# A change to a kernel

A Trainium2 kernel in raw Bass for eight cores. Each change is traced through the code before it is run; then its result is given, and at the end why.

## The inputs

From the reference program:

~~~python
kernel_name = 'mk_seq_preln_d1_jaxref_1024_38ab86'
~~~

The reference program's inputs, by name, type and shape, before any split over the cores:

~~~text
L0_attn_x: float32 [4, 4096, 1024]
L0_attn_log_A: float32 [1024, 64]
L0_attn_B_param: float32 [1024, 64]
L0_attn_C_param: float32 [1024, 64]
L0_attn_D_param: float32 [1024]
L0_attn_log_dt: float32 [1024]
L0_attn_ln_gamma: float32 [1024]
L0_attn_ln_beta: float32 [1024]
L0_attn_W_out: float32 [1024, 1024]
L0_attn_b_out: float32 [1024]
L0_ffn_gate_w: float32 [16, 1024]
L0_ffn_gate_b: float32 [16]
L0_ffn_We1: float32 [16, 1024, 512]
L0_ffn_be1: float32 [16, 512]
L0_ffn_We2: float32 [16, 512, 1024]
L0_ffn_be2: float32 [16, 1024]
L0_ffn_We3: float32 [16, 1024, 512]
L0_ffn_be3: float32 [16, 512]
L0_ffn_ws1: float32 [1024, 1024]
L0_ffn_bs1: float32 [1024]
L0_ffn_ws2: float32 [1024, 1024]
L0_ffn_bs2: float32 [1024]
L0_ffn_ws3: float32 [1024, 1024]
L0_ffn_bs3: float32 [1024]
~~~

## The kernel

This version passes the check below. Parts that the changes do not touch are left out, as marked.

~~~python
import numpy as np
from contextlib import ExitStack
import concourse.bass as bass
import concourse.mybir as mybir
from concourse.bass_utils import run_bass_kernel_spmd
F32 = mybir.dt.float32
I32 = mybir.dt.int32
AF = mybir.ActivationFunctionType
ALU = mybir.AluOpType
AXX = mybir.AxisListType.X
D, N, Q, TOK = 1024, 64, 128, 2048
NT = TOK // 128
NB = 64
EPS = 1e-5
NE, IC = 16, 512
NSLOT = 40
NRUN = 27
NID = 96
W1C, W2C = 9216, 5120
SKIP = 4096.0
E2S = 132
S_SUM, S_SQ, S_MU, S_V1, S_S, S_NB, S_Q1, S_MR = 0, 32, 64, 96, 128, 160, 192, 208
S_SUM3, S_SQ3, S_MU3, S_R33 = 224, 240, 256, 272
S_T0, S_T1, S_T2 = 288, 320, 352
LNB = ((0, 2), (2, 6), (6, 12), (12, 20), (20, 28), (28, 32))
RT_OR, RT_SC, RT_T, RT_S1, RT_S2, RT_SEL = 0, 256, 512, 768, 1024, 1280
RT_MX, RT_SM, RT_RS, RT_GS, RT_RK, RT_GT = 1536, 1552, 1568, 1584, 1648, 1712
RT_PT, RT_CA, RT_CB = 1792, 2304, 2688
RT_NBK, RT_IA, RT_IB, RT_BASE, RT_PF = 3072, 3088, 3120, 3152, 3168
RT_EID, RT_EQ, RT_CM, RT_C48 = 0, 128, 3296, 3200
NCONST = 14
BASE = 16512
class Seq:
    def __init__(self, sem):
        self.sem = sem
        self.n = 0
    def up(self):
        self.n += 1
        return self.sem
def sorted_id(j):
    return (j % 3) * NRUN + j // 3
def build_nc():
    nc = bass.Bass("TRN2", target_bir_lowering=False)
    def ain(name, shape):
        return nc.dram_tensor(name, shape, F32, kind="ExternalInput").ap()
    def internal(name, shape):
        return nc.dram_tensor(name, shape, F32, kind="Internal").ap()
# ... lines 48 to 53 left out
    wc1a = ain("wc1a", [NE * 128, 4096]); wc1b = ain("wc1b", [NE * 128, W1C - 4096]); wc2 = ain("wc2", [NE * 128, W2C])
    ws1 = ain("ws1", [D, D]); ws2 = ain("ws2", [D, D]); ws3 = ain("ws3", [D, D])
    eye = ain("eye", [128, 128]); mk = ain("mk", [128, 128])
    io = ain("io", [128, E2S]);
# ... lines 58 to 64 left out
    out = nc.dram_tensor("out", [TOK, D], F32, kind="ExternalOutput").ap()
    lad = internal("lad", [128, 512])
    ytd = internal("ytd", [D, TOK])
    xb1d = internal("xb1d", [TOK, D])
    xfd = internal("xfd", [TOK, D])
    partd = internal("partd", [TOK, D])
    xt3d = internal("xt3d", [128, 4096])
    xsd = internal("xsd", [NSLOT * 128, D])
    ysd = internal("ysd", [NSLOT * 128, D])
    with ExitStack() as stack:
        def at(name, off, cols, dt=F32):
            return nc.alloc_sbuf_tensor_at(name, [128, cols], dt, offset=BASE + 4 * off)
        def sem(name):
            return stack.enter_context(nc.semaphore(name))
        U = at("U", 0, 32768)
        GAM = at("GAM", 36864, 1024); BET = at("BET", 37888, 1024); JNK = at("JNK", 38912, 1024)
        GW = at("GW", 39936, 1024)
        P1A = at("P1A", 40960, 512); P1T = at("P1T", 41472, 512); P1B = at("P1B", 41984, 512)
        P1C = at("P1C", 42496, 512); P2A = at("P2A", 43008, 512); P2T = at("P2T", 43520, 512)
        MB = [at("MB%d" % i, 32768 + 3072 * i, 3072) for i in range(2)]
        E2 = [at("E2%d" % i, 38912 + 1056 * i, 1056) for i in range(2)]
        GP = [at("GP%d" % i, 41024 + 1024 * i, 1024) for i in range(4)]
        LAB = [at("LAB%d" % i, 45120 + 1024 * i, 1024) for i in range(2)]
        SEV = at("SEV", 47168, 256); STT = at("STT", 47424, 256)
        CF = [at("CF%d" % i, 47680 + 256 * i, 256) for i in range(2)]
        HB = [at("HB%d" % i, 48192 + 264 * i, 264) for i in range(2)]
        YST = [at("YST%d" % i, 48720 + 512 * i, 512) for i in range(2)]
        LA = at("LA", 49744, 512); CB = at("CB", 50256, 512); A128 = at("A128", 50768, 512)
        MK = at("MK", 51280, 128); IO = at("IO", 51408, E2S)
        JB = at("JB", 51576, 1); FLC = at("FLC", 51584, 1)
        KE = at("KE", 51592, 128); KGB = at("KGB", 51720, NE); bcol = at("bcol", 51736, 32)
        gwT = at("gwT", 51768, 256); STA = at("STA", 52024, 416); LTS = at("LTS", 52440, 128)
        ONE = at("ONE", 52568, 128); I48 = at("I48", 52712, 48)
        ERV = at("ERV", 52760, 16); PCL = at("PCL", 52776, 1); IDX = at("IDX", 51280, NID, I32); K32 = at("K32", 51544, 32)
        POS = at("POS", 52832, 32, I32); WTS = at("WTS", 52864, 32); DCL = at("DCL", 52896, 8)
        ZB = at("ZB", 52904, 256)
        XT = [at("XT%d" % i, 16384 + 4096 * i, 4096) for i in range(4)]
        XF = [at("XF%d" % i, 40960 + 1024 * i, 1024) for i in range(2)]
        XB1 = [at("XB1%d" % i, 43008 + 1024 * i, 1024) for i in range(2)]
        XL = [at("XL%d" % i, 45056 + 1024 * i, 1024) for i in range(3)]
        BO = at("BO", 48128, 1024); BS2 = at("BS2", 49152, 1024)
        WS1 = at("WS1", 32768, 8192); WS3 = [at("WS3%d" % i, 4096 * i, 4096) for i in range(2)]
        WS2 = at("WS2", 8192, 8192)
        HTS = at("HTS", 41984, 4096); SIL = at("SIL", 46080, 1024); ZST = at("ZST", 47104, 2048)
        XFB = at("XFB", 49152, 2048); RT = at("RT", 47104, 4096); LG = at("LG", 50432, 512)
        X1 = [at("X1a", 16384, W1C), at("X1b", 32768, W1C), at("X1c", 5120, W1C)]
        X2 = [at("X2a", 25600, W2C), at("X2b", 0, W2C), at("X2c", 41984, W2C)]
        XTE = at("XTE", 30720, 1024)
        XS = [at("XS0", 31744, 1024), at("XS1", 49152, 1024)]
        YB = [at("YB0", 50176, 1024), at("YB1", 47104, 1024)]
        T1E = at("T1E", 48128, 512); SLE = at("SLE", 48640, 512)
        HE = at("HE", 14336, 512); HTE = at("HTE", 14848, 512)
        XT3 = at("XT3", 5120, 4096)
        V1 = [at("V1a", 20480, 4096), at("V1b", 9216, 4096)]
        V3 = [at("V3a", 32768, 4096), at("V3b", 16384, 4096)]
        V2 = [at("V2a", 25600, 4096), at("V2b", 41984, 4096)]
        H2 = at("H2", 36864, 4096); SIL2 = at("SIL2", 48128, 1024)
        G1 = [at("G1a", 0, 1024), at("G1b", 1024, 1024), at("G1c", 2048, 1024)]
        G2 = [at("G2a", 3072, 1024), at("G2b", 4096, 1024), at("G2c", 40960, 1024)]
        PT = [at("PTa", 15360, 1024), at("PTb", 30720, 1024), at("PTc", 31744, 1024)]
        ACC = [at("ACC0", 13312, 1024), at("ACC1", 46080, 1024), at("ACC2", 29696, 1024),
               at("ACC3", 24576, 1024)]
        OST = [at("OST0", 47104, 1024), at("OST1", 50176, 1024)]
        PS = [stack.enter_context(nc.psum_tensor("ps%d" % i, [128, 512], F32))
              for i in range(4)]
        PY = [stack.enter_context(nc.psum_tensor("py%d" % i, [128, 1024], F32))
              for i in range(2)]
        def bank(i):
            return PS[i][:, :] if i < 4 else PY[(i - 4) // 2][:, (i % 2) * 512:(i % 2) * 512 + 512]
        ld_const = sem("ld_const"); ld_p1 = sem("ld_p1"); ld_gam = sem("ld_gam")
        ld_x = [sem("ld_x%d" % i) for i in range(len(LNB))]
        st_lad = sem("st_lad"); ld_lab = [sem("ld_lab%d" % i) for i in range(2)]
        st_y = [sem("st_y%d" % i) for i in range(2)]; st_zero = sem("st_zero")
# ... lines 138 to 149 left out
        ld_e2 = [sem("ld_e2%d" % i) for i in range(3)]
        ld_xs = [sem("ld_xs%d" % i) for i in range(2)]
        st_ys = [sem("st_ys%d" % i) for i in range(2)]
        ld_v13 = [sem("ld_v13a"), sem("ld_v13b")]; ld_v2 = [sem("ld_v2a"), sem("ld_v2b")]
        ld_g = [sem("ld_g%d" % i) for i in range(3)]
        ld_pt = [sem("ld_pt%d" % i) for i in range(3)]
# ... lines 156 to 176 left out
        t_xe = sem("t_xe"); s_xe = sem("s_xe"); t_l1 = sem("t_l1"); v_t1 = sem("v_t1")
        s_sl = sem("s_sl"); v_t3 = sem("v_t3"); v_he = sem("v_he"); t_he = sem("t_he")
        s_he = sem("s_he"); t_l2 = sem("t_l2"); v_ye = sem("v_ye")
        v_ga = sem("v_ga"); v_cb = sem("v_cb")
# ... lines 181 to 183 left out
        def x_src(j):
            src = xo if j < NT else xg
            return src[(j % NT) * 128:(j % NT + 1) * 128, :]
        def u_tile(j):
            c = NT + j if j < NT else j - NT
            return U[:, c * 1024:c * 1024 + 1024]
        def batch_of(j):
            return max(k for k in range(len(LNB)) if LNB[k][0] <= j)
        def wot_block(dcc, h):
            o = (dcc * 2 + h) * 1024
            return U[:, o:o + 512]
        def yg_block(tt, dcc):
            return bass.AP(U, dcc * 2048 + 512 + 256 * (tt % 2), [[32768, 128], [1024, 2], [1, 256]])
        def yg_tile(tt, dcc, k):
            o = (dcc * 2 + k // 2) * 1024 + 512 + 256 * (tt % 2) + (k % 2) * 128
            return U[:, o:o + 128]
        def block_rows(ten, j):
            i = sorted_id(j)
            return ten[i * 64:(i + 1) * 64, :]
        def side(i):
            return slice(64 * i, 64 * i + 64)
        def half_buf(ten, j):
            return ten[:, (j % 2) * 1024:(j % 2) * 1024 + 1024]
        def rows(ten, j):
            return ten[j * 128:(j + 1) * 128, :]
        @block.tensor
        def pe_program(t):
            def tr(dst, src, ident, first, last):
                return t.matmul(dst, src, ident, is_transpose=True, start=first, stop=last,
                                skip_group_check=True)
# ... lines 214 to 218 left out
            def kernels(b):
# ... lines 220 to 222 left out
                for g in range(4):
                    for nh in range(2):
                        k = 2 * g + nh
                        for q in range(4):
                            r = slice(32 * q, 32 * q + 32)
                            past = E2[b % 2][r, k * E2S:k * E2S + 128]
                            ins = t.matmul(PS[q][:, g * 128:g * 128 + 128], past,
# ... lines 230 to 246 left out
            def across(b):
                t.wait_ge(v_sc, b + 1)
                for g in range(4):
                    for nh in range(2):
                        k = 2 * g + nh
                        o = (g // 2) * 512 + (g % 2) * 192
                        for q in range(4):
                            r = slice(32 * q, 32 * q + 32)
                            ins = t.matmul(PY[b % 2][r, o:o + 128],
                                           HB[b % 2][r, 7 + k * 32:39 + k * 32],
# ... lines 257 to 271 left out
            def by_features(j):
                t.wait_ge(v_xf, j + 1)
                if j > 0:
                    t.wait_ge(s_xt, j)
                for hb in range(2):
                    for k in range(4):
                        o = (hb * 4 + k) * 128
                        ins = tr(bank(6 + hb)[:, k * 128:(k + 1) * 128], XF[j % 2][:, o:o + 128], KE[:, :],
                                 k == 0, k == 3)
                ins.then_inc(t_xt, 1)
            def direct(tt, dcc):
                n = tt * 8 + dcc
                if n >= 2:
                    t.wait_ge(v_yd, n - 1)
                for k in range(4):
                    o = (NT + tt * 4 + k) * 1024 + dcc * 128
                    ins = tr(bank(4 + n % 2)[:, k * 128:(k + 1) * 128], U[:, o:o + 128], KE[:, :],
                             k == 0, k == 3)
                ins.then_inc(t_ut, 1)
# ... lines 291 to 309 left out
            def up1(u):
                g, ic = u // 8, u % 8
                for dcc in range(8):
                    w0 = dcc * 1024 + ic * 128
                    t.matmul(PS[u % 2][:, :], WS1[:, w0:w0 + 128], XT[g][:, dcc * 512:dcc * 512 + 512],
                             start=dcc == 0, stop=dcc == 7, skip_group_check=True)
            def up3(u):
                g, ic = u // 8, u % 8
                for dcc in range(8):
                    w3 = dcc * 512 + (ic % 4) * 128
                    ins = t.matmul(PS[2 + u % 2][:, :], WS3[ic // 4][:, w3:w3 + 128],
                                   XT[g][:, dcc * 512:dcc * 512 + 512], start=dcc == 0,
                                   stop=dcc == 7, skip_group_check=True)
                ins.then_inc(t_hs, 1)
# ... lines 324 to 373 left out
                            ins = t.matmul(bank(4 + 2 * (n % 2) + h),
                                           HTS[:, ic * 512 + k * 128:ic * 512 + k * 128 + 128],
                                           WS2[:, ic * 1024 + h * 512:ic * 1024 + h * 512 + 512],
                                           start=ic == 0, stop=ic == 7, skip_group_check=True)
                    ins.then_inc(t_zs, 1)
            def rows_by_features(s):
                t.wait_ge(ld_xs[s % 2], 32 * (s // 2 + 1))
                if s == 0:
                    t.wait_ge(v_hs, 24)
                else:
                    t.wait_ge(s_xe, 2 * s)
                for hb in range(2):
                    for k in range(4):
                        o = hb * 512 + k * 128
                        ins = tr(PS[hb][:, k * 128:(k + 1) * 128], XS[s % 2][:, o:o + 128], KE[:, :],
                                 k == 0, k == 3)
                    ins.then_inc(t_xe, 1)
            def second(s):
                t.wait_ge(s_he, s + 1)
                if s == 0:
                    t.wait_ge(v_zs, 12)
                else:
                    t.wait_ge(v_ye, s)
                for i in range(2):
                    t.wait_ge(ld_e2[(2 * s + i) % 3], 16 * ((2 * s + i) // 3 + 1))
                for ic in range(4):
                    for h in range(2):
                        o = ic * 1024 + h * 512
                        for i in range(2):
                            ins = t.matmul(bank(5 + h)[side(i), :], HTE[:, ic * 128 + 64 * i:ic * 128 + 64 * i + 64],
                                           X2[(2 * s + i) % 3][:, o:o + 512], start=ic == 0, stop=ic == 3,
                                           tile_position=(0, 64 * i), skip_group_check=True)
                ins.then_inc(t_l2, 1)
            rows_by_features(0)
            for s in range(NSLOT):
                if s > 0:
                    t.wait_ge(v_he, s)
                for c in range(8):
                    if c % 4 == 0:
                        for i in range(2):
                            t.wait_ge((ld_e1a, ld_e1b)[c // 4][(2 * s + i) % 3], 16 * ((2 * s + i) // 3 + 1))
                        t.wait_ge(s_xe, 2 * s + c // 4 + 1)
                    for h in range(2):
                        o = (c // 4) * 4096 + h * 2048 + (c % 4) * 512
                        for i in range(2):
                            ins = t.matmul(PS[2 + h][side(i), :], XTE[:, c * 128 + 64 * i:c * 128 + 64 * i + 64],
                                           X1[(2 * s + i) % 3][:, o:o + 512], start=c == 0, stop=c == 7,
                                           tile_position=(0, 64 * i), skip_group_check=True)
                    if c == 3:
                        ins.then_inc(t_l1a, 1)
                ins.then_inc(t_l1, 1)
                if s + 1 < NSLOT:
                    rows_by_features(s + 1)
                if s > 0:
                    second(s - 1)
                else:
                    t.wait_ge(v_zs, 12)
                t.wait_ge(v_he, s + 1)
                for k in range(4):
                    ins = tr(bank(4)[:, k * 128:(k + 1) * 128], HE[:, k * 128:(k + 1) * 128], KE[:, :],
                             k == 0, k == 3)
                ins.then_inc(t_he, 1)
            second(NSLOT - 1)
            t.wait_ge(s_xe, 2 * NSLOT)
            for u in range(8):
                hf, ic4 = 1 - u // 4, u % 4
                if u % 4 == 0:
                    t.wait_ge(ld_v13[hf], 48 if hf == 1 else 32)
                if u >= 2:
                    t.wait_ge(v_h2, u - 1)
                for dcc in range(8):
                    w0 = dcc * 512 + ic4 * 128
                    mov = XT3[:, dcc * 512:dcc * 512 + 512]
                    t.matmul(PS[u % 2][:, :], V1[hf][:, w0:w0 + 128], mov, start=dcc == 0,
                             stop=dcc == 7, skip_group_check=True)
                    ins = t.matmul(PS[2 + u % 2][:, :], V3[hf][:, w0:w0 + 128], mov, start=dcc == 0,
                                   stop=dcc == 7, skip_group_check=True)
                ins.then_inc(t_h2, 1)
            t.wait_ge(ld_v2[0], 16)
            t.wait_ge(ld_v2[1], 16)
            t.wait_ge(v_ye, NSLOT)
            for k in range(4):
                if k >= 2:
# ... lines 457 to 469 left out
        def act_program(s):
            for k in range(len(LNB)):
                a, e = LNB[k]
                s.wait_ge(ld_x[k], 16 * (e - a))
# ... lines 474 to 490 left out
            def decays(b):
                s.wait_ge(p_ar, b + 1)
                s.activation(E2[b % 2][:, :], E2[b % 2][:, :], AF.Exp).then_inc(s_e2, 1)
            def entries(b):
                s.wait_ge(ld_lab[b % 2], 16 * (b // 2 + 1))
                if b >= 2:
                    s.wait_ge(t_it, b - 1)
                s.activation(bass.AP(MB[b % 2], 128, [[3072, 128], [192, 16], [1, 64]]), LAB[b % 2][:, :],
                             AF.Exp, scale=JB[:, 0:1]).then_inc(s_bt, 1)
            def outputs(b):
                s.wait_ge(t_in, b + 1)
                if b >= 2:
                    s.wait_ge(st_y[b % 2], 64 * (b // 2))
                s.copy(YST[b % 2][:, :], bass.AP(PY[b % 2], 0, [[1024, 128], [512, 2], [192, 2], [1, 128]])
                       ).then_inc(s_y, 1)
            def carries(b):
                if b >= 2:
                    s.wait_ge(v_sc, b - 1)
                s.copy(bass.AP(CF[b % 2], 1, [[256, 128], [32, 8], [1, 31]]),
                       bass.AP(A128, b * 8, [[512, 128], [1, 8], [0, 31]])).then_inc(s_cf, 1)
# ... lines 511 to 536 left out
                def features(j):
                    s.wait_ge(t_xt, j + 1)
                    for hb in range(2):
                        o = hb * 2048 + (j % 4) * 128
                        ins = s.copy(bass.AP(XT[j // 4], o, [[4096, 128], [512, 4], [1, 128]]), bank(6 + hb))
                    ins.then_inc(s_xt, 1)
# ... lines 543 to 559 left out
            for u in range(24):
                ic = u % 8
                s.wait_ge(t_hs, u + 1)
                if u >= 2:
                    s.wait_ge(v_hs, u - 1)
                else:
                    s.wait_ge(p_xb, NT)
                s.activation(SIL[:, (u % 2) * 512:(u % 2) * 512 + 512], PS[u % 2][:, :], AF.Silu,
# ... lines 568 to 571 left out
            def rows_out(s_):
                for hb in range(2):
                    s.wait_ge(t_xe, 2 * s_ + hb + 1)
                    s.copy(XTE[:, hb * 512:hb * 512 + 512], PS[hb][:, :]).then_inc(s_xe, 1)
            rows_out(0)
            for n in range(NSLOT):
                s.wait_ge(v_t1, n + 1)
                if n > 0:
                    s.wait_ge(v_he, n)
                s.activation(SLE[:, :], T1E[:, :], AF.Silu).then_inc(s_sl, 1)
                if n + 1 < NSLOT:
                    rows_out(n + 1)
                s.wait_ge(t_he, n + 1)
                s.copy(HTE[:, :], bank(4)).then_inc(s_he, 1)
            for u in range(8):
# ... lines 587 to 590 left out
                else:
                    s.wait_ge(v_he, NSLOT)
                c = 8 + hf * 4 + ic4
                s.activation(SIL2[:, (u % 2) * 512:(u % 2) * 512 + 512], PS[u % 2][:, :], AF.Silu,
                             bias=bcol[:, c:c + 1], scale=1.0).then_inc(s_h2, 1)
        @block.vector
        def dve_program(v):
            seq = Seq(v_seq)
            def done(ins):
                ins.then_inc(seq.up(), 1)
                v.wait_ge(v_seq, seq.n)
            def st(c0, k):
                return STA[:, c0 + LNB[k][0]:c0 + LNB[k][1]]
            def variances(k):
                v.wait_ge(s_stat, 2 * LNB[k][1])
                v.tensor_scalar_mul(st(S_MU, k), st(S_SUM, k), 1.0 / D).then_inc(seq.up(), 1)
                done(v.scalar_tensor_tensor(st(S_T0, k), st(S_SUM, k), 1.0 / D / D, st(S_SUM, k), ALU.mult, ALU.mult))
                done(v.scalar_tensor_tensor(st(S_V1, k), st(S_SQ, k), 1.0 / D, st(S_T0, k), ALU.mult,
                                            ALU.subtract))
                done(v.tensor_scalar(st(S_T0, k), st(S_V1, k), 1.0 + EPS, EPS * EPS, ALU.mult, ALU.add))
                v.reciprocal(st(S_T1, k), st(S_T0, k)).then_inc(v_rin, 1)
            def factors(k):
                v.wait_ge(s_rt, k + 1)
                done(v.tensor_tensor(st(S_T1, k), st(S_S, k), st(S_S, k), ALU.mult))
                done(v.tensor_tensor(st(S_T1, k), st(S_T0, k), st(S_T1, k), ALU.mult))
                done(v.tensor_scalar(st(S_T1, k), st(S_T1, k), -0.5, 1.5, ALU.mult, ALU.add))
                done(v.tensor_tensor(st(S_S, k), st(S_S, k), st(S_T1, k), ALU.mult))
            def applied(k):
                for j in range(LNB[k][0], LNB[k][1]):
                    v.scalar_tensor_tensor(u_tile(j), u_tile(j), STA[:, S_MU + j:S_MU + j + 1], GAM[:, :],
                                           ALU.subtract, ALU.mult).then_inc(v_gm, 1)
                for j in range(LNB[k][0], LNB[k][1]):
                    v.wait_ge(v_gm, j + 1)
                    v.scalar_tensor_tensor(u_tile(j), u_tile(j), STA[:, S_S + j:S_S + j + 1], BET[:, :],
                                           ALU.mult, ALU.add).then_inc(u_ok, 1)
            def gate_weights():
                v.memset(gwT[:, :], 0.0).then_inc(seq.up(), 1)
                for i in range(2):
                    v.memset(CF[i][:, :], 0.0).then_inc(v_cf, 1)
                    v.memset(HB[i][:, 0:8], 0.0).then_inc(v_hb, 1)
                v.wait_ge(v_seq, seq.n)
                v.wait_ge(t_gw, 1)
                v.tensor_copy(bass.AP(gwT, 0, [[256, 128], [32, 8], [1, 16]]),
                              bass.AP(PS[2], 0, [[512, 128], [16, 8], [1, 16]])).then_inc(v_gw, 1)
            def parameters():
                v.wait_ge(s_exp, 2)
                v.scalar_tensor_tensor(P2A[:, :], P2A[:, :], -1.0, P2T[:, :], ALU.mult,
                                       ALU.mult).then_inc(v_la2, 1)
                v.tensor_tensor(CB[:, :], P1B[:, :], P1C[:, :], ALU.mult).then_inc(seq.up(), 1)
                v.wait_ge(s_exp, 4)
                v.scalar_tensor_tensor(LA[:, :], P1A[:, :], -1.0, P1T[:, :], ALU.mult, ALU.mult).then_inc(v_la, 1)
                v.wait_ge(v_seq, seq.n)
                v.tensor_tensor(CB[:, :], CB[:, :], P1T[:, :], ALU.mult).then_inc(v_cb0, 1)
                v.wait_ge(v_la, 1)
                v.tensor_scalar_mul(A128[:, :], LA[:, :], 128.0).then_inc(v_la, 1)
# ... lines 646 to 655 left out
            def q16(c0):
                return STA[:, c0:c0 + 16]
# ... lines 658 to 668 left out
            def masked(b):
                for q in range(4):
                    v.wait_ge(t_m, b + 1)
                    if b >= 2:
                        v.wait_ge(t_it, b - 1)
                    elif b == 1:
                        v.wait_ge(u_ok, 2 * NT)
                    v.tensor_tensor(bass.AP(MB[b % 2], q * 192, [[3072, 128], [768, 4], [1, 128]]),
                                    bass.AP(PS[q], 0, [[512, 128], [128, 4], [1, 128]]),
                                    bass.AP(MK, 0, [[128, 128], [0, 4], [1, 128]]), ALU.mult).then_inc(v_m, 1)
# ... lines 679 to 694 left out
            def direct(tt, dcc):
                n = tt * 8 + dcc
                v.wait_ge(t_ut, n + 1)
                if tt > 0:
                    v.wait_ge(ld_yg[tt % 2], 16 * (8 * (tt // 2 + 1) - (tt + 1) % 2))
                elif dcc == 0:
                    v.wait_ge(ld_yg[0], 16 * 7)
                elif dcc == 7:
                    v.wait_ge(ld_y7, 16)
                v.scalar_tensor_tensor(yg_block(tt, dcc), bass.AP(PY[0], (n % 2) * 512, [[1024, 128], [256, 2], [1, 256]]),
                                       DCL[:, dcc:dcc + 1], yg_block(tt, dcc),
                                       ALU.mult, ALU.add).then_inc(v_yd, 1)
            for dcc in range(8):
                direct(0, dcc)
            for ti in range(NT):
# ... lines 710 to 712 left out
                def st(c0):
                    return STA[:, c0 + ti:c0 + ti + 1]
                def done(ins):
                    ins.then_inc(seq.up(), 1)
                    v.wait_ge(v_seq, seq.n)
# ... lines 718 to 720 left out
                for h in range(2):
                    c = slice(h * 512, h * 512 + 512)
                    ins = v.tensor_tensor(xl[:, c], PS[2 * (ti % 2) + h][:, :], xl[:, c], ALU.add)
                ins.then_inc(v_x1, 1)
# ... lines 725 to 737 left out
            def ra(o, dims):
                return bass.AP(RT, o, [[4096, 128]] + dims)
            def over_e(o):
                return ra(o, [[1, 16], [0, 16]])
            def all_e(o):
                return ra(o, [[16, 16], [1, 16]])
            def done(ins):
                ins.then_inc(seq.up(), 1)
                v.wait_ge(v_seq, seq.n)
            def gated(u):
                g, ic = u // 8, u % 8
                v.wait_ge(s_hs, u + 1)
                if u == 0:
                    v.wait_ge(t_xt, NT)
                    for b2 in range(2):
                        v.wait_ge(st_xf[b2], 128)
                        v.wait_ge(st_xb[b2], 128)
                elif ic == 0:
                    v.wait_ge(t_zs, 4 * g)
# ... lines 757 to 775 left out
            def member(i):
                return ra(RT_SC + i, [[16, 16], [4, 4]])
            for n, (i, k) in enumerate([(0, 1), (0, 2), (0, 3), (1, 2), (1, 3), (2, 3)]):
                done(v.tensor_tensor(ra(RT_GT if n else RT_GS, [[4, 16], [1, 4]]), member(i), member(k),
                                     ALU.add))
                if n:
# ... lines 782 to 807 left out
            def places():
# ... lines 809 to 835 left out
                for c, upto in ((0, a), (48, RT_C48)):
                    done(v.tensor_tensor(ra(RT_CM, blk), ra(upto, [[0, 48], [1, 16]]),
                                         bass.AP(I48, 0, [[48, 128], [1, 48], [0, 16]]), ALU.is_le))
                    done(v.tensor_reduce(ra(RT_EID + c, [[1, 48]]), ra(RT_CM, blk), axis=AXX, op=ALU.add))
                done(v.tensor_scalar_min(ra(RT_EID, all_id), ra(RT_EID, all_id), 15.0))
                done(v.memset(ra(RT_EQ, all_id), 0.0))
                for k in range(3):
                    o, n = NRUN * k, [[1, NRUN - 1]]
                    done(v.tensor_tensor(ra(RT_EQ + o + 1, n), ra(RT_EID + o + 1, n), ra(RT_EID + o, n),
                                         ALU.is_equal))
                done(v.tensor_scalar_mul(ra(RT_EQ, all_id), ra(RT_EQ, all_id), SKIP))
                done(v.tensor_scalar(ra(RT_EID, all_id), ra(RT_EID, all_id), 128.0, PCL[:, 0:1],
                                     ALU.mult, ALU.add))
                done(v.tensor_tensor(ra(RT_EID, all_id), ra(RT_EID, all_id), ra(RT_EQ, all_id), ALU.add))
# ... lines 850 to 866 left out
            def rows_out(s):
                v.wait_ge(t_l2, s + 1)
                if s >= 2:
                    v.wait_ge(st_ys[s % 2], 32 * (s // 2))
                y = YB[s % 2]
                for h in range(2):
                    c = slice(h * 512, h * 512 + 512)
                    for i in range(2):
                        ins = v.tensor_tensor(y[side(i), c], bank(5 + h)[side(i), :],
                                              X2[(2 * s + i) % 3][side(i), 4096 + h * 512:4608 + h * 512], ALU.add)
                ins.then_inc(v_ye, 1)
            for b2 in range(2):
                v.wait_ge(st_pt[b2], 96)
                v.wait_ge(st_sc[b2], 256)
            for s in range(NSLOT):
                v.wait_ge(t_l1, s + 1)
                for i in range(2):
                    ins = v.tensor_tensor(T1E[side(i), :], PS[2][side(i), :],
                                          X1[(2 * s + i) % 3][side(i), 8192:8704], ALU.add)
                ins.then_inc(v_t1, 1)
                if s > 0:
                    v.wait_ge(t_he, s)
                for i in range(2):
                    ins = v.tensor_tensor(HE[side(i), :], PS[3][side(i), :],
                                          X1[(2 * s + i) % 3][side(i), 8704:9216], ALU.add)
                ins.then_inc(v_t3, 1)
                v.wait_ge(v_t3, s + 1)
                v.wait_ge(s_sl, s + 1)
                v.tensor_tensor(HE[:, :], HE[:, :], SLE[:, :], ALU.mult).then_inc(v_he, 1)
                if s > 0:
                    rows_out(s - 1)
            rows_out(NSLOT - 1)
            def summed(i):
                acc = PT[i % 3] if i < 12 else ACC[i - 12]
                v.wait_ge(ld_g[i % 3], 32 * (i // 3 + 1))
                if i < 12:
                    v.wait_ge(ld_pt[i % 3], 16 * (i // 3 + 1))
                else:
                    v.wait_ge(ld_acc, 64)
                v.scalar_tensor_tensor(acc[:, :], G1[i % 3][:, :], WTS[:, i:i + 1], acc[:, :],
                                       ALU.mult, ALU.add).then_inc(v_ga, 1)
                v.wait_ge(v_ga, i + 1)
                v.scalar_tensor_tensor(acc[:, :], G2[i % 3][:, :], WTS[:, 16 + i:17 + i], acc[:, :],
                                       ALU.mult, ALU.add).then_inc(v_cb, 1)
# ... lines 911 to 917 left out
                if u >= 1:
                    summed(2 * u - 2)
                    summed(2 * u - 1)
            summed(14)
            summed(15)
            for b2 in range(2):
                v.wait_ge(st_ys[b2], 16 * NSLOT)
            v.wait_ge(v_cb, NT)
            for k in range(4):
                v.wait_ge(t_z2, k + 1)
                if k >= 2:
                    v.wait_ge(st_f[k % 2], 16)
                b = 4 + 2 * (k % 2)
# ... lines 931 to 934 left out
        def pool_program(g):
# ... lines 936 to 943 left out
            def exponents(b):
                if b >= 2:
                    g.wait_ge(t_m, b - 1)
                    g.wait_ge(p_gp, b - 1)
                g.tensor_tensor(bass.AP(E2[b % 2], 0, [[1056, 128], [E2S, 8], [1, E2S]]),
                                bass.AP(LA, b * 8, [[512, 128], [1, 8], [0, E2S]]),
                                bass.AP(IO, 0, [[E2S, 128], [0, 8], [1, E2S]]), ALU.mult).then_inc(p_ar, 1)
# ... lines 951 to 967 left out
            def with_bias(j):
                g.wait_ge(v_x1, j + 1)
                if j >= 2:
                    g.wait_ge(st_xb[j % 2], 16 * (j // 2))
                g.tensor_tensor(XB1[j % 2][:, :], XL[j % 3][:, :], BS2[:, :], ALU.add).then_inc(p_xb, 1)
# ... lines 973 to 984 left out
            g.wait_ge(v_pos, 1)
            for b2 in range(2):
                g.wait_ge(st_xf[b2], 128)
            g.wait_ge(st_zero, 16 * NSLOT)
            for j in range(NT):
                if j == 0:
# ... lines 991 to 1001 left out
            def gathered(dst, src, j, landing):
                i = sorted_id(j)
                g.indirect_dma_start(dst, None, src, bass.IndirectOffsetOnAxis(ap=IDX[:, i:i + 1], axis=0),
                                     bounds_check=last_row, oob_is_err=False).then_inc(landing[j % 3], 16)
            def layer1a(j):
                gathered(X1[j % 3][:, 0:4096], wc1a, j, ld_e1a)
            def layer1b(j):
                gathered(X1[j % 3][:, 4096:W1C], wc1b, j, ld_e1b)
            def layer2(j):
                gathered(X2[j % 3][:, :], wc2, j, ld_e2)
            g.wait_ge(t_hs, 24)
# ... lines 1013 to 1016 left out
            for j in range(2):
                layer2(j)
            g.wait_ge(t_zs, 12)
            layer1a(2)
            layer1b(2)
            layer2(2)
            for s in range(NSLOT):
                later = [j for j in (2 * s + 3, 2 * s + 4) if j < 2 * NSLOT]
                if later:
                    g.wait_ge(t_l1a, s + 1)
                for j in later:
                    layer1a(j)
                if later:
                    g.wait_ge(v_he, s + 1)
                for j in later:
                    layer1b(j)
                if s > 0:
                    g.wait_ge(v_ye, s)
                    layer2(2 * s + 1)
                    if 2 * s + 2 < 2 * NSLOT:
                        layer2(2 * s + 2)
            for b2 in range(2):
                g.wait_ge(st_ys[b2], 16 * NSLOT)
            g.wait_ge(v_he, NSLOT)
            for i in range(NT):
                if i >= 3:
                    g.wait_ge(v_cb, i - 2)
                for buf, c in ((G1, 0), (G2, 16)):
                    g.indirect_dma_start(buf[i % 3][:, :], None, ysd,
                                         bass.IndirectOffsetOnAxis(ap=POS[:, c + i:c + i + 1], axis=0)
                                         ).then_inc(ld_g[i % 3], 16)
        @block.sync
        def sp_program(y):
# ... lines 1050 to 1056 left out
            def steps(b):
                if b >= 2:
                    y.wait_ge(s_bt, b - 1)
                y.dma_start(out=LAB[b % 2][:, :], in_=bass.AP(lad.tensor, b * 1024, [[0, 128], [1, 1024]])
                            ).then_inc(ld_lab[b % 2], 16)
            def weights(ten, src):
                return (bass.AP(ten, 0, [[8192, 128], [1024, 8], [1, 1024]]),
                        bass.AP(src.tensor, 0, [[D, 128], [128 * D, 8], [1, D]]))
            def outputs(b):
                y.wait_ge(s_y, b + 1)
                for q in range(4):
                    y.dma_start(out=bass.AP(ytd.tensor, (b * 16 + q) * TOK, [[128, 16], [4 * TOK, 4], [1, 128]]),
                                in_=bass.AP(YST[b % 2], (32 * q + 16) * 512, [[512, 16], [128, 4], [1, 128]])
                                ).then_inc(st_y[b % 2], 16)
            def by_rows(tt, dcc, landing):
                y.dma_start(out=yg_block(tt, dcc),
                            in_=bass.AP(ytd.tensor, dcc * 128 * TOK + tt * 512, [[TOK, 128], [256, 2], [1, 256]])
                            ).then_inc(landing, 16)
# ... lines 1075 to 1077 left out
            for b in range(NB):
# ... lines 1079 to 1087 left out
                if b >= 57:
                    for b2 in range(2):
                        y.wait_ge(st_y[b2], 64 * 4 * (b - 56))
                    y.wait_ge(t_it, 48)
                    by_rows(0, b - 57, ld_yg[0])
            outputs(NB - 1)
            def halves(ten, src, hf):
                return (bass.AP(ten, 0, [[4096, 128], [512, 8], [1, 512]]),
                        bass.AP(src.tensor, hf * 512, [[D, 128], [128 * D, 8], [1, 512]]))
            for b2 in range(2):
                y.wait_ge(st_y[b2], 64 * (NB // 2))
            by_rows(0, 7, ld_y7)
            y.wait_ge(p_zb, 1)
# ... lines 1101 to 1108 left out
            for ti in range(NT):
# ... lines 1110 to 1113 left out
                if ti == NT - 1:
                    y.wait_ge(t_w, NT)
                    o, i = halves(WS3[0], ws3, 0)
                    y.dma_start(out=o, in_=i).then_inc(ld_ws3[0], 16)
                y.wait_ge(v_xf, ti + 1)
                y.dma_start(out=rows(xfd, ti), in_=XF[ti % 2][:, :]).then_inc(st_xf[ti % 2], 16)
                for k in range(3 * ti, min(3 * ti + 3, NSLOT)):
                    y.dma_start(out=rows(xsd, k), in_=bass.AP(ZB, 0, [[256, 128], [0, 4], [1, 256]])
                                ).then_inc(st_zero, 16)
                y.wait_ge(p_xb, ti + 1)
                y.dma_start(out=rows(xb1d, ti), in_=XB1[ti % 2][:, :]).then_inc(st_xb[ti % 2], 16)
                if ti + 3 < NT:
                    y.dma_start(out=XL[ti % 3][:, :], in_=x_src(ti + 3)).then_inc(ld_xl[ti % 3], 16)
            o, i = halves(WS3[1], ws3, 1)
            y.dma_start(out=o, in_=i).then_inc(ld_ws3[1], 16)
            o, i = weights(WS2, ws2)
# ... lines 1130 to 1132 left out
            y.wait_ge(v_pos, 1)
            for b2 in range(2):
                y.wait_ge(st_xb[b2], 128)
            for n in range(12):
                if n >= 2:
                    y.wait_ge(st_pt[n % 2], 16 * (n // 2))
                y.dma_start(out=half_buf(ZST, n), in_=rows(xb1d, n)).then_inc(ld_xb[n % 2], 16)
                if n == 8:
                    for b2 in range(2):
                        y.wait_ge(st_sc[b2], 256)
                    y.wait_ge(st_xt3, 16)
                    for j in range(4):
                        y.dma_start(out=XS[j // 2][side(j % 2), :], in_=block_rows(xsd, j)).then_inc(ld_xs[j // 2], 16)
                if n >= 1:
                    y.wait_ge(v_zs, n)
                    y.dma_start(out=rows(partd, n - 1), in_=half_buf(ZST, n - 1)).then_inc(st_pt[(n - 1) % 2], 16)
            y.wait_ge(v_zs, 12)
            y.dma_start(out=rows(partd, 11), in_=half_buf(ZST, 11)).then_inc(st_pt[1], 16)
            def down(hf):
                return (bass.AP(V2[hf], 0, [[4096, 128], [1024, 4], [1, 1024]]),
                        bass.AP(ws2.tensor, hf * 512 * D, [[D, 128], [128 * D, 4], [1, D]]))
            def stored(s):
                for i in range(2):
                    y.dma_start(out=block_rows(ysd, 2 * s + i), in_=YB[s % 2][side(i), :]).then_inc(st_ys[s % 2], 16)
            for s in range(NSLOT):
                y.wait_ge(t_xe, 2 * s + 2)
                if s + 2 < NSLOT:
                    for i in range(2):
                        y.dma_start(out=XS[s % 2][side(i), :], in_=block_rows(xsd, 2 * s + 4 + i)
                                    ).then_inc(ld_xs[s % 2], 16)
                if s == NSLOT - 1:
                    y.wait_ge(v_he, NSLOT - 1)
                    y.wait_ge(st_xt3, 16)
                    y.dma_start(out=XT3[:, :], in_=xt3d).then_inc(ld_v13[1], 16)
                    o, i = halves(V1[1], ws1, 1)
                    y.dma_start(out=o, in_=i).then_inc(ld_v13[1], 16)
                if s >= 1:
                    y.wait_ge(v_ye, s)
                    stored(s - 1)
            y.wait_ge(v_he, NSLOT)
            o, i = halves(V3[1], ws3, 1)
            y.dma_start(out=o, in_=i).then_inc(ld_v13[1], 16)
            o, i = down(1)
            y.dma_start(out=o, in_=i).then_inc(ld_v2[1], 16)
            o, i = halves(V1[0], ws1, 0)
            y.dma_start(out=o, in_=i).then_inc(ld_v13[0], 16)
            o, i = halves(V3[0], ws3, 0)
            y.dma_start(out=o, in_=i).then_inc(ld_v13[0], 16)
            y.wait_ge(v_ye, NSLOT)
            stored(NSLOT - 1)
            o, i = down(0)
            y.dma_start(out=o, in_=i).then_inc(ld_v2[0], 16)
            for k in range(4):
                y.dma_start(out=ACC[k][:, :], in_=rows(xb1d, 12 + k)).then_inc(ld_acc, 16)
            y.wait_ge(t_xe, 2 * NSLOT)
            y.wait_ge(t_l1, NSLOT)
            for i in range(14):
                if i < 12:
# ... lines 1191 to 1199 left out
            for b3 in range(3):
                y.wait_ge(st_o[b3], 64)
            for b2 in range(2):
                y.wait_ge(st_f[b2], 32)
    return nc
def _consts():
    def row(a):
        return np.tile(np.asarray(a, np.float32)[None, :], (128, 1))
    return {"eye": np.eye(128, dtype=np.float32), "mk": np.tril(np.ones((128, 128), np.float32)),
            "io": row(np.arange(E2S) - 64.0),
            "jb": (64.0 + np.arange(128, dtype=np.float32))[:, None].copy(),
            "lts": np.triu(np.ones((128, 128), np.float32), 1), "k32": row(64.0 * np.arange(32)),
            "i48": row(np.arange(48)), "erv": row(16.0 - np.arange(16)),
            "pcl": np.arange(128, dtype=np.float32)[:, None].copy()}
def _last_first(a):
    return np.ascontiguousarray(a.reshape(NT, 128, D)[:, ::-1, :]).reshape(TOK, D)
def _by_quads(a):
    return np.ascontiguousarray(a.reshape(256, 4, 2, 32).transpose(1, 3, 0, 2).reshape(128, 512))
def _expert_rows(i):
    w1 = i["L0_ffn_We1"].reshape(16, 8, 128, 512).transpose(0, 2, 1, 3).reshape(16, 128, 4096)
    w3 = i["L0_ffn_We3"].reshape(16, 8, 128, 512).transpose(0, 2, 1, 3).reshape(16, 128, 4096)
    w2 = i["L0_ffn_We2"].reshape(16, 4, 128, 1024).transpose(0, 2, 1, 3).reshape(16, 128, 4096)
    def every(b):
        return np.broadcast_to(b[:, None, :], (16, 128, b.shape[1]))
    a = np.concatenate([w1[:, :, :2048], w3[:, :, :2048]], 2)
    b = np.concatenate([w1[:, :, 2048:], w3[:, :, 2048:], every(i["L0_ffn_be1"]), every(i["L0_ffn_be3"])], 2)
    c = np.concatenate([w2, every(i["L0_ffn_be2"])], 2)
    return [np.ascontiguousarray(m.reshape(2048, -1)) for m in (a, b, c)]
def _bcolh(i):
    o = np.zeros((128, 32), np.float32)
    o[:, 8:16] = i["L0_ffn_bs1"].reshape(8, 128).T
    o[:, 16:24] = i["L0_ffn_bs3"].reshape(8, 128).T
    return o
_NC_CACHE = {}
def make_in_maps(i):
# ... lines 1235 to 1237 left out
    dt = np.tile(i["L0_attn_log_dt"][:, None], (1, N))
    def every(a):
        return np.tile(a[None, :], (128, 1))
    base = {
# ... lines 1242 to 1245 left out
        "wc1a": wc1a, "wc1b": wc1b, "wc2": wc2,
        "ws1": i["L0_ffn_ws1"], "ws2": i["L0_ffn_ws2"], "ws3": i["L0_ffn_ws3"],
        "gamb": every(i["L0_attn_ln_gamma"]), "betb": every(i["L0_attn_ln_beta"]),
        "bcolh": _bcolh(i), "dcolh": i["L0_attn_D_param"].reshape(8, 128).T.copy(),
# ... lines 1250 to 1264 left out
def kernel(**inputs):
    i = {k: np.ascontiguousarray(np.asarray(vv, np.float32)) for k, vv in inputs.items()}
    if "nc" not in _NC_CACHE:
        _NC_CACHE["nc"] = build_nc()
    nc = _NC_CACHE["nc"]
    in_maps = make_in_maps(i)
    res = run_bass_kernel_spmd(nc, in_maps, core_ids=list(range(8)))
    outp = np.empty((4, 4096, D), np.float32)
    for k in range(8):
        b, h = k // 2, k % 2
        outp[b, h * TOK:(h + 1) * TOK, :] = _last_first(np.asarray(res.results[k]["out"]))
    return outp
~~~

## The check

Each version is built for the chip and then run in the instruction-level simulator with its race detector on. The run must end, and the outputs must be finite and agree with the reference within bounds. A version can fail by a data race, a semaphore race, a deadlock, NaN or inf, wrong values, a read of memory that it has not written, or a refusal by the build. The simulator fills memory that was never written with NaN and refuses most reads of bytes that still belong to an earlier tile.

## Change 1, to the kernel above

~~~diff
--- before.py
+++ after.py
@@ -14,7 +14,8 @@
 EPS = 1e-5
 NE, IC = 16, 512
 NSLOT = 40
-NRUN = 27
+NBLK = 79
+RUN = ((0, 27), (27, 26), (53, 26))
 NID = 96
 W1C, W2C = 9216, 5120
 SKIP = 4096.0
@@ -38,7 +39,7 @@
         self.n += 1
         return self.sem
 def sorted_id(j):
-    return (j % 3) * NRUN + j // 3
+    return RUN[j % 3][0] + j // 3
 def build_nc():
     nc = bass.Bass("TRN2", target_bir_lowering=False)
     def ain(name, shape):
@@ -116,7 +117,7 @@
         HE = at("HE", 14336, 512); HTE = at("HTE", 14848, 512)
         XT3 = at("XT3", 5120, 4096)
         V1 = [at("V1a", 20480, 4096), at("V1b", 9216, 4096)]
-        V3 = [at("V3a", 32768, 4096), at("V3b", 16384, 4096)]
+        V3 = [at("V3a", 16384, 4096), at("V3b", 32768, 4096)]
         V2 = [at("V2a", 25600, 4096), at("V2b", 41984, 4096)]
         H2 = at("H2", 36864, 4096); SIL2 = at("SIL2", 48128, 1024)
         G1 = [at("G1a", 0, 1024), at("G1b", 1024, 1024), at("G1c", 2048, 1024)]
@@ -200,6 +201,8 @@
         def block_rows(ten, j):
             i = sorted_id(j)
             return ten[i * 64:(i + 1) * 64, :]
+        def sides(s):
+            return range(2) if 2 * s + 1 < NBLK else range(1)
         def side(i):
             return slice(64 * i, 64 * i + 64)
         def half_buf(ten, j):
@@ -377,7 +380,7 @@
                                            start=ic == 0, stop=ic == 7, skip_group_check=True)
                     ins.then_inc(t_zs, 1)
             def rows_by_features(s):
-                t.wait_ge(ld_xs[s % 2], 32 * (s // 2 + 1))
+                t.wait_ge(ld_xs[s % 2], 32 * (s // 2) + 16 * len(sides(s)))
                 if s == 0:
                     t.wait_ge(v_hs, 24)
                 else:
@@ -399,7 +402,7 @@
                 for ic in range(4):
                     for h in range(2):
                         o = ic * 1024 + h * 512
-                        for i in range(2):
+                        for i in sides(s):
                             ins = t.matmul(bank(5 + h)[side(i), :], HTE[:, ic * 128 + 64 * i:ic * 128 + 64 * i + 64],
                                            X2[(2 * s + i) % 3][:, o:o + 512], start=ic == 0, stop=ic == 3,
                                            tile_position=(0, 64 * i), skip_group_check=True)
@@ -415,7 +418,7 @@
                         t.wait_ge(s_xe, 2 * s + c // 4 + 1)
                     for h in range(2):
                         o = (c // 4) * 4096 + h * 2048 + (c % 4) * 512
-                        for i in range(2):
+                        for i in sides(s):
                             ins = t.matmul(PS[2 + h][side(i), :], XTE[:, c * 128 + 64 * i:c * 128 + 64 * i + 64],
                                            X1[(2 * s + i) % 3][:, o:o + 512], start=c == 0, stop=c == 7,
                                            tile_position=(0, 64 * i), skip_group_check=True)
@@ -839,8 +842,8 @@
                     done(v.tensor_reduce(ra(RT_EID + c, [[1, 48]]), ra(RT_CM, blk), axis=AXX, op=ALU.add))
                 done(v.tensor_scalar_min(ra(RT_EID, all_id), ra(RT_EID, all_id), 15.0))
                 done(v.memset(ra(RT_EQ, all_id), 0.0))
-                for k in range(3):
-                    o, n = NRUN * k, [[1, NRUN - 1]]
+                for o, length in RUN:
+                    n = [[1, length - 1]]
                     done(v.tensor_tensor(ra(RT_EQ + o + 1, n), ra(RT_EID + o + 1, n), ra(RT_EID + o, n),
                                          ALU.is_equal))
                 done(v.tensor_scalar_mul(ra(RT_EQ, all_id), ra(RT_EQ, all_id), SKIP))
@@ -871,7 +874,7 @@
                 y = YB[s % 2]
                 for h in range(2):
                     c = slice(h * 512, h * 512 + 512)
-                    for i in range(2):
+                    for i in sides(s):
                         ins = v.tensor_tensor(y[side(i), c], bank(5 + h)[side(i), :],
                                               X2[(2 * s + i) % 3][side(i), 4096 + h * 512:4608 + h * 512], ALU.add)
                 ins.then_inc(v_ye, 1)
@@ -880,19 +883,20 @@
                 v.wait_ge(st_sc[b2], 256)
             for s in range(NSLOT):
                 v.wait_ge(t_l1, s + 1)
-                for i in range(2):
+                for i in sides(s):
                     ins = v.tensor_tensor(T1E[side(i), :], PS[2][side(i), :],
                                           X1[(2 * s + i) % 3][side(i), 8192:8704], ALU.add)
                 ins.then_inc(v_t1, 1)
                 if s > 0:
                     v.wait_ge(t_he, s)
-                for i in range(2):
+                for i in sides(s):
                     ins = v.tensor_tensor(HE[side(i), :], PS[3][side(i), :],
                                           X1[(2 * s + i) % 3][side(i), 8704:9216], ALU.add)
                 ins.then_inc(v_t3, 1)
                 v.wait_ge(v_t3, s + 1)
                 v.wait_ge(s_sl, s + 1)
-                v.tensor_tensor(HE[:, :], HE[:, :], SLE[:, :], ALU.mult).then_inc(v_he, 1)
+                r = slice(0, 64 * len(sides(s)))
+                v.tensor_tensor(HE[r, :], HE[r, :], SLE[r, :], ALU.mult).then_inc(v_he, 1)
                 if s > 0:
                     rows_out(s - 1)
             rows_out(NSLOT - 1)
@@ -921,7 +925,7 @@
             summed(14)
             summed(15)
             for b2 in range(2):
-                v.wait_ge(st_ys[b2], 16 * NSLOT)
+                v.wait_ge(st_ys[b2], 16 * NSLOT - 16 * b2)
             v.wait_ge(v_cb, NT)
             for k in range(4):
                 v.wait_ge(t_z2, k + 1)
@@ -1021,7 +1025,7 @@
             layer1b(2)
             layer2(2)
             for s in range(NSLOT):
-                later = [j for j in (2 * s + 3, 2 * s + 4) if j < 2 * NSLOT]
+                later = [j for j in (2 * s + 3, 2 * s + 4) if j < NBLK]
                 if later:
                     g.wait_ge(t_l1a, s + 1)
                 for j in later:
@@ -1032,11 +1036,11 @@
                     layer1b(j)
                 if s > 0:
                     g.wait_ge(v_ye, s)
-                    layer2(2 * s + 1)
-                    if 2 * s + 2 < 2 * NSLOT:
-                        layer2(2 * s + 2)
+                    for j in (2 * s + 1, 2 * s + 2):
+                        if j < NBLK:
+                            layer2(j)
             for b2 in range(2):
-                g.wait_ge(st_ys[b2], 16 * NSLOT)
+                g.wait_ge(st_ys[b2], 16 * NSLOT - 16 * b2)
             g.wait_ge(v_he, NSLOT)
             for i in range(NT):
                 if i >= 3:
@@ -1152,12 +1156,12 @@
                 return (bass.AP(V2[hf], 0, [[4096, 128], [1024, 4], [1, 1024]]),
                         bass.AP(ws2.tensor, hf * 512 * D, [[D, 128], [128 * D, 4], [1, D]]))
             def stored(s):
-                for i in range(2):
+                for i in sides(s):
                     y.dma_start(out=block_rows(ysd, 2 * s + i), in_=YB[s % 2][side(i), :]).then_inc(st_ys[s % 2], 16)
             for s in range(NSLOT):
                 y.wait_ge(t_xe, 2 * s + 2)
                 if s + 2 < NSLOT:
-                    for i in range(2):
+                    for i in sides(s + 2):
                         y.dma_start(out=XS[s % 2][side(i), :], in_=block_rows(xsd, 2 * s + 4 + i)
                                     ).then_inc(ld_xs[s % 2], 16)
                 if s == NSLOT - 1:
@@ -1166,14 +1170,14 @@
                     y.dma_start(out=XT3[:, :], in_=xt3d).then_inc(ld_v13[1], 16)
                     o, i = halves(V1[1], ws1, 1)
                     y.dma_start(out=o, in_=i).then_inc(ld_v13[1], 16)
+                    o, i = halves(V3[1], ws3, 1)
+                    y.dma_start(out=o, in_=i).then_inc(ld_v13[1], 16)
                 if s >= 1:
                     y.wait_ge(v_ye, s)
                     stored(s - 1)
-            y.wait_ge(v_he, NSLOT)
-            o, i = halves(V3[1], ws3, 1)
-            y.dma_start(out=o, in_=i).then_inc(ld_v13[1], 16)
             o, i = down(1)
             y.dma_start(out=o, in_=i).then_inc(ld_v2[1], 16)
+            y.wait_ge(v_he, NSLOT)
             o, i = halves(V1[0], ws1, 0)
             y.dma_start(out=o, in_=i).then_inc(ld_v13[0], 16)
             o, i = halves(V3[0], ws3, 0)
~~~

### Trace

1. Hunks in order.
 - `NRUN = 27` is replaced by `NBLK = 79` and `RUN = ((0, 27), (27, 26), (53, 26))`.
 - `sorted_id` uses `RUN[j % 3][0] + j // 3`.
 - `V3a` and `V3b` swap offsets: `V3[0]` at 16384, `V3[1]` at 32768.
 - New `sides(s)`: two sides, or one when `2 * s + 1 >= 79`.
 - `rows_by_features` gets a new `ld_xs` wait value.
 - `second` (PE): its matmul loop uses `sides(s)`.
 - The PE layer-1 matmul loop uses `sides(s)`.
 - `places`: the `RT_EQ` compare runs over `RUN`.
 - Vector `rows_out`, the T1E and HE additions, and the HE product are limited to the present sides.
 - Vector and Pool wait for `st_ys` at `16 * NSLOT - 16 * b2`.
 - Pool: gathers are limited to `j < NBLK`.
 - Sync: `stored` and the XS loads use `sides`; the `V3[1]` load moves into s = 39; `down(1)` moves ahead of the `v_he >= 40` wait.

2. Is 79 enough blocks? There are 2048 tokens with two choices each (weights `WTS` at i and 16+i), so 4096 rows over 16 experts. The sum of ceilings over 64 is at most (4096 + 16·63)/64 = 79.75, hence 79. Capacity holds.

3. Ids. Residue 0 has j = 0..78, 27 blocks, ids 0..26. Residue 1 has j = 1..76, 26 blocks, ids 27..52. Residue 2 has j = 2..77, 26 blocks, ids 53..78. Each id occurs once. The highest xsd row is 79·64 = 5056, below 5120. The `RT_EQ` compares cover lengths 26, 25 and 25, starting after each run's first block, so the first block in each buffer is always fetched. `IDX` holds 96 columns. Indices are consistent.

4. `sides(s)`: s = 0 gives 2; s = 38 gives 77 < 79, so 2; s = 39 gives 79 < 79 false, so 1. Slot 39 holds block 78 only, which uses `X1[0]` and `X2[0]`.

5. XS loads. `ld_xs[1]` serves slots 1, 3, ..., 39. The first load gives 32, and s = 1, 3, ..., 35 give 32 each for slots up to 37, making 19·32 = 608; s = 37 loads `sides(39)`, 16 more, making 624. The PE wait for s = 39 is `32 * (s // 2) + 16 * len(sides(s))` = 608 + 16 = 624. Met exactly. Rows 64..127 of XS1 keep slot 37's data, so the full transpose reads written bytes.

6. The early `V3[1]` load writes words 32768..36863, inside `X1b` (32768..41983). Does anything still use `X1[1]`? Its last block is now 76, in slot 38. The load follows `y.wait_ge(v_he, NSLOT - 1)`, that is 39. Vector reaches that after `t_l1 >= 39` and after both bias additions of slot 38, which are followed by `v.wait_ge(v_t3, s + 1)` and `s_sl`. The gather of block 76 was itself awaited by PE in slot 38. These bytes are free.

7. Other late loads. `down(1)` writes `V2b` at 41984, the space of `X2c`, last block 77. The s = 39 trip has `y.wait_ge(v_ye, s)` = 39, after vector `rows_out(38)`. That closes it. `V3[0]` at 16384..20479 lies in `X1a`, and `v_he >= 40` still precedes it. `ld_v13[1]` still receives three loads, 48, against PE's 48.

8. Stores. `st_ys[0]` gets 20 slots·32 = 640 = 16·40. `st_ys[1]` gets 19·32 + 16 = 624 = 640 − 16. Both final waits match.

9. Gather counts against PE's waits. Pool issues `layer2(0)`, `layer2(1)`, `layer2(2)`, then for s = 1 blocks 3 and 4, for s = 38 blocks 77 and 78, and for s = 39 candidates 79 and 80, both refused by `if j < NBLK`. `ld_e2[1]` therefore counts j = 1, 4, ..., 76: 26 gathers, 26·16 = 416. `ld_e2[0]` counts 27 gathers, 432.

10. Which waits does PE make in slot 39? In `second`, the wait loop stands just above the edited matmul loop:
 `for i in range(2): t.wait_ge(ld_e2[(2 * s + i) % 3], 16 * ((2 * s + i) // 3 + 1))`.
 The hunk begins at `for ic in range(4)` and alters only the inner matmul loop. For s = 39, i = 0: block 78, index 0, 16·27 = 432, met. For i = 1: block 79, index 1, 79 // 3 = 26, so 16·27 = 432. Only 416 ever arrives.

11. The same question for layer 1, which comes earlier. The PE lines are
 `for i in range(2): t.wait_ge((ld_e1a, ld_e1b)[c // 4][(2 * s + i) % 3], 16 * ((2 * s + i) // 3 + 1))`.
 The hunk starts below them, at the `s_xe` wait, so `range(2)` stays. In slot 39 with c = 0, i = 1, PE asks `ld_e1a[1] >= 432`. Pool's `later` list is blocks 3, 4 at s = 0; 77, 78 at s = 37; at s = 38 candidates 79 and 80 drop out. Block 2 is printed. Blocks 0 and 1 fall in lines 1013 to 1016, left out and unchanged. The old wait of 432 for block 79 was met by 27 gathers through j = 79; one is now removed, leaving 416 if those lines issue one gather per block. The `ld_e2` count is fully printed and short without that assumption.

12. Could another increment fill the 16? `gathered` is the only printed incrementer of these semaphores, through `landing[j % 3]`. A gather whose row is skipped still counts as an issued gather, but block 79 is not issued at all. The Trainium skill says that a DMA's completion posts the increments; no DMA means none.

13. Consequence. PE stops at the head of slot 39, so `t_l1` stays at 39. Vector waits at `v.wait_ge(t_l1, 40)`; ScalarE waits for `v_t1 >= 40`; Sync waits for `v_he >= 40`; Pool waits for `st_ys` values that need slot 39's store. Nothing advances.

14. Anything met earlier? Slots 0 to 38 keep two sides and their old waits. The early loads of steps 6 and 7 are ordered. The partition-limited operands (`HE[r, :]` on rows 0..63) are legal, and T1E's and HE's upper halves were written in slot 38. No earlier fault was found.

15. Forecast: the block count, the buffers and the store counts are consistent, but two PE wait loops still demand a 27th gather into residue 1. On every schedule PE waits for 432 where 416 arrives, in the last slot, and the run hangs.

Verdict before the run: it deadlocks (chance of passing: 2 in 100).

### Result

The version deadlocked.

~~~text
DeadlockException: Deadlock detected!
simulate(): machine quiescent with 5 timeline(s) still parked — deadlock:
  Core 0: PE is stuck at I-9854 (EventSemaphore, just before kernel.py:422): ld_e1a1 (Sem141) is 416 and must be >= 432. Everything found on this core that adds to it has run; PL I-15609 (DMACopy, kernel.py:1008) is the last in program order.
  Core 0: DVE is stuck at I-14509 (EventSemaphore, just before kernel.py:887): t_l1 (Sem231) is 39 and must be >= 40. PE I-9874 (Matmult, kernel.py:422) would add 1, but comes 20 instructions after I-9854, where PE is stuck.
  Core 0: SP is stuck at I-16703 (EventSemaphore, just before kernel.py:1160): v_ye (Sem239) is 38 and must be >= 39. DVE I-14521 (TensorTensor, kernel.py:878) would add 1, but comes 12 instructions after I-14509, where DVE is stuck; 1 more instruction would add to it.
  Core 0: PL is stuck at I-15628 (EventSemaphore, just after kernel.py:1008): v_ye (Sem239) is 38 and must be >= 39. DVE I-14521 (TensorTensor, kernel.py:878) would add 1, but comes 12 instructions after I-14509, where DVE is stuck; 1 more instruction would add to it.
  Core 0: ACT is stuck at I-11712 (EventSemaphore, just before kernel.py:584): v_t1 (Sem232) is 39 and must be >= 40. DVE I-14510 (TensorTensor, kernel.py:887) would add 1, but comes 1 instruction after I-14509, where DVE is stuck.
~~~

## Trying a fix

Steps 10 and 11 found this. PE is parked on ld_e1a1, 416 against 432, which is block 79's gather that NBLK = 79 removed. The e1b half and ld_e2 in second(39) ask for the same missing gather, so both wait loops need sides(s).

~~~diff
--- before.py
+++ after.py
@@ -398,5 +398,5 @@
                 else:
                     t.wait_ge(v_ye, s)
-                for i in range(2):
+                for i in sides(s):
                     t.wait_ge(ld_e2[(2 * s + i) % 3], 16 * ((2 * s + i) // 3 + 1))
                 for ic in range(4):
@@ -414,5 +414,5 @@
                 for c in range(8):
                     if c % 4 == 0:
-                        for i in range(2):
+                        for i in sides(s):
                             t.wait_ge((ld_e1a, ld_e1b)[c // 4][(2 * s + i) % 3], 16 * ((2 * s + i) // 3 + 1))
                         t.wait_ge(s_xe, 2 * s + c // 4 + 1)
~~~

In slot 39 PE now waits only for block 78, whose three gathers bring residue 0 to 432. Slots 0 to 38 keep every wait, and no matmul of slot 39 reads block 79. The remaining risk is what the hang hid: the moved down(1), the 624 store total, and the rows of ysd's block 79 that stay unwritten. The counts and buffer lifetimes agree, so a pass is likely. Chance of passing: 90 in 100.

The patched version passed the check.

The run confirms that PE now gets past slot 39 and that the store counts, the early `V3[1]` load and the moved `down(1)` pass together; no hunk was tested alone, and the patched version was not run on a chip. The patch cures the fault: it drops only the waits for block 79's gathers, which are not issued, and gives up no part of the change. These are three separate gathers, one each on `ld_e1a[1]`, `ld_e1b[1]` and `ld_e2[1]`, not one gather that three waits share. Issuing block 79's gathers again would meet the counts too, but would take back a part of the change.

## Why change 1 failed

The rule comes from the code: a wait must not exceed the increments issued. Before the change, Pool's `j < 2 * NSLOT` let block 79's two layer-1 gathers through and the unconditional `layer2(2 * s + 1)` issued its third, so both wait loops could run over two sides in every slot. A chip would hang too, since the Trainium skill's page on debugging hangs names unsatisfiable semaphore waits as a cause; chip not run.

The trace in hindsight. The forecast before change 1 was right, and the patched version passes. Step 11 decided it. It was conditional on left-out lines for blocks 0 and 1, and the message's 416 settles that. Step 10's `ld_e2` count is also right, but that wait was not reached.

Step 13 is false in two places. "Sync waits for `v_he >= 40`": Sync is parked earlier, in its s = 39 trip, at `y.wait_ge(v_ye, s)`, 38 against 39. "Pool waits for `st_ys` values that need slot 39's store": Pool is parked at `g.wait_ge(v_ye, s)` for s = 39, also 38 against 39. Both need `rows_out(38)`, which needs `second(38)`, placed after PE's slot 39 layer 1. Step 3's "highest xsd row" is one too high: 5056 is the exclusive end of block id 78, whose last row is 5055; its conclusion stands.

To carry over. When a change drops the last block of a ring of gathers, recount the increments per ring slot and check every consumer's wait loop in the final trip, not only the compute loop under it.
